# A change to a kernel

A Trainium2 kernel in Tile. Each change is traced through the code before it is run; then its result is given, and at the end why.

## The inputs

From the reference program:

~~~python
kernel_name = 'mk_gnn_preln_d1_gnn_r8_bad59f'
def setup_inputs(seed: int=0):
    np.random.seed(seed)
    _w = jnp.asarray
    def _rec_inputs():
        import jax
        import jax.numpy as jnp
        _gk = jax.random.key(seed)
        x = -0.0003713 + 1 * jax.random.normal(jax.random.fold_in(_gk, 1), (12500, 256), jnp.float32)
        src = jax.random.randint(jax.random.fold_in(_gk, 2), (200000,), 0, 12500, jnp.int32)
        dst = jnp.minimum((12500 * jax.random.uniform(jax.random.fold_in(_gk, 3), (200000,)) ** 2.0).astype(jnp.int32), 99999)
        _o = jnp.argsort(dst, stable=True)
        src = src[_o]
        dst = dst[_o]
        return (x, src, dst)
    x, src, dst = _rec_inputs()
    def _L0_gnn_setup():
        import jax, jax.numpy as jnp
        import numpy as np
        N, HID, HEADS = (6250, 256, 8)
        D = HID // HEADS
        E = 100000
        def _gnn_layer(x, edge_index, Wq, bq, Wk, bk, Wv, bv, Wskip, bskip, gamma, beta):
            n = x.shape[0]
            src, dst = (edge_index[0], edge_index[1])
            q = (x @ Wq + bq).reshape(n, HEADS, D)
            k = (x @ Wk + bk).reshape(n, HEADS, D)
            v = (x @ Wv + bv).reshape(n, HEADS, D)
            logits = jnp.einsum('ehd,ehd->eh', q[dst], k[src]) / jnp.sqrt(jnp.float32(D))
            seg_max = jax.ops.segment_max(logits, dst, num_segments=n)
            expv = jnp.exp(logits - seg_max[dst])
            denom = jax.ops.segment_sum(expv, dst, num_segments=n)
            attn = expv / denom[dst]
            agg = jax.ops.segment_sum(attn[:, :, None] * v[src], dst, num_segments=n)
            out = agg.reshape(n, HID) + (x @ Wskip + bskip)
            h = jax.nn.gelu(out, approximate=False)
            y = x + h
            mu = jnp.mean(y, axis=-1, keepdims=True)
            var = jnp.var(y, axis=-1, keepdims=True)
            return (y - mu) / jnp.sqrt(var + 1e-05) * gamma + beta
        key = jax.random.key(seed)
        ks = jax.random.split(key, 12)
        s = 0.02
        x = jax.random.normal(ks[0], (N, HID), dtype=jnp.float32)
        edge_index = jax.random.randint(ks[1], (2, E), 0, N, dtype=jnp.int64)
        Wq = jax.random.normal(ks[2], (HID, HID), dtype=jnp.float32) * s
        bq = jnp.zeros((HID,), dtype=jnp.float32)
        Wk = jax.random.normal(ks[3], (HID, HID), dtype=jnp.float32) * s
        bk = jnp.zeros((HID,), dtype=jnp.float32)
        Wv = jax.random.normal(ks[4], (HID, HID), dtype=jnp.float32) * s
        bv = jnp.zeros((HID,), dtype=jnp.float32)
        Wskip = jax.random.normal(ks[5], (HID, HID), dtype=jnp.float32) * s
        bskip = jnp.zeros((HID,), dtype=jnp.float32)
        gamma = jnp.ones((HID,), dtype=jnp.float32)
        beta = jnp.zeros((HID,), dtype=jnp.float32)
        return {'x': x, 'edge_index': edge_index, 'Wq': Wq, 'bq': bq, 'Wk': Wk, 'bk': bk, 'Wv': Wv, 'bv': bv, 'Wskip': Wskip, 'bskip': bskip, 'gamma': gamma, 'beta': beta}
    _L0_gnn_all = _L0_gnn_setup()
    _L0_gnn_in = {k: v for k, v in _L0_gnn_all.items() if k in ('Wq', 'bq', 'Wk', 'bk', 'Wv', 'bv', 'Wskip', 'bskip', 'gamma', 'beta')}
    del _L0_gnn_all
    return {'x': x, 'src': src, 'dst': dst, 'L0_gnn_Wq': _L0_gnn_in['Wq'], 'L0_gnn_bq': _L0_gnn_in['bq'], 'L0_gnn_Wk': _L0_gnn_in['Wk'], 'L0_gnn_bk': _L0_gnn_in['bk'], 'L0_gnn_Wv': _L0_gnn_in['Wv'], 'L0_gnn_bv': _L0_gnn_in['bv'], 'L0_gnn_Wskip': _L0_gnn_in['Wskip'], 'L0_gnn_bskip': _L0_gnn_in['bskip'], 'L0_gnn_gamma': _L0_gnn_in['gamma'], 'L0_gnn_beta': _L0_gnn_in['beta']}
~~~

## The kernel

This version passes the check below. Parts that the changes do not touch are left out, as marked.

~~~python
import math
from contextlib import ExitStack
import concourse.bass as bass
import concourse.tile as tile
from concourse import mybir
from concourse._compat import with_exitstack
from concourse.bass import ds
from concourse.masks import make_identity
F32 = mybir.dt.float32
BF16 = mybir.dt.bfloat16
I32 = mybir.dt.int32
AF = mybir.ActivationFunctionType
OP = mybir.AluOpType
AX = mybir.AxisListType
SP = mybir.EngineType.SP
PSUM = bass.MemoryType.PSUM
DRAM = bass.MemoryType.DRAM
P = 128
HEADS = 8
BIG = 1.0e38
OFF = 1 << 20
EPS = 1e-5
S = 8
K = 3
CH = K * P
WN = 64
NARROW = {0: 0, 2: 32, 1: 64, 3: 96}
WNN = 32
USED = {WNN: 30, WN: 60}
FIN_FIRST = 10
# ... lines 31 to 36 stand in the diff
@with_exitstack
def gnn_kernel(ctx: ExitStack, tc: tile.TileContext, x, src, dst, Wq, bq, Wk, bk, Wv, bv,
               Wskip, bskip, gamma, beta, out):
    nc = tc.nc
    N, HID = x.shape
    E = src.shape[0]
    D = HID // HEADS
    KC = HID // P
    SUMS = HEADS * (D + 1)
    KV = 2 * HID
    NBLK = N // P + 1
    NP = NBLK * P
    NB = next(n for n in (7, 6, 5, 4, 3, 2, 1) if NBLK % n == 0)
    assert HID % P == 0 and NP + P <= OFF and NBLK <= P and N > P
    dram = ctx.enter_context(tc.tile_pool(name="dram", bufs=1, space=DRAM))
    consts = ctx.enter_context(tc.tile_pool(name="consts", bufs=1))
    h_tab = dram.tile([NP + WN, HID], F32, name="h_tab")
    kv_tab = dram.tile([NP, KV], F32, name="kv_tab")
    ident = consts.tile([P, P], F32, name="ident")
    make_identity(nc, ident)
    w_s = consts.tile([P, KC, HID], F32, name="w_s")
    w_q = consts.tile([P, KC, HID], F32, name="w_q")
    one_row = consts.tile([3, P], BF16, name="one_row")
    b_q3 = consts.tile([3, 2, HID], BF16, name="b_q3")
    b_s3 = consts.tile([3, 2, HID], BF16, name="b_s3")
    nc.vector.memset(one_row, 1.0)
    gam = consts.tile([P, HID], F32, name="gam")
    b_o3 = consts.tile([3, 2, HID], BF16, name="b_o3")
    eps = consts.tile([P, 1], F32, name="eps")
    nc.vector.memset(eps, EPS)
    def weights(t, w):
        return nc.sync.dma_start(t, w.rearrange("(c p) n -> p c n", p=P))
    def rows(t, a):
        return nc.scalar.dma_start(t, bass.AP(tensor=a.tensor, offset=a.offset,
                                              ap=[[0, t.shape[0]], [1, HID]]))
    def pieces(b3, b, scale):
        with tc.tile_pool(name="pcs", bufs=1) as pool:
            left = pool.tile([3, 3, HID], F32, name="left")
            t = pool.tile([3, 3, HID], BF16, name="piece")
            own = pool.tile([3, 2], F32, name="piece_of")
            nc.gpsimd.iota(own, pattern=[[1, 2]], base=0, channel_multiplier=1,
                           allow_small_or_imprecise_dtypes=True)
            rows(left[:, 0, :], b)
            nc.vector.tensor_scalar(left[:, 0, :], left[:, 0, :], scale, None, op0=OP.mult)
            for i in range(3):
                nc.vector.tensor_copy(t[:, i, :], left[:, i, :])
                if i < 2:
                    nc.vector.tensor_tensor(left[:, i + 1, :], left[:, i, :], t[:, i, :],
                                            op=OP.subtract)
            nc.vector.tensor_scalar(own[:, 1:2], own[:, 0:1], 0.0, None, op0=OP.is_equal)
            nc.vector.tensor_scalar(left[:, 0, :], t[:, 0, :], own[:, 1:2], None, op0=OP.mult)
            for i in (1, 2):
                nc.vector.tensor_scalar(own[:, 1:2], own[:, 0:1], float(i), None,
                                        op0=OP.is_equal)
                nc.vector.scalar_tensor_tensor(left[:, 0, :], t[:, i, :], own[:, 1:2],
                                               left[:, 0, :], op0=OP.mult, op1=OP.add)
            for i in range(2):
                nc.vector.tensor_copy(b3[:, i, :], left[:, 0, :])
    def transposed(pool, psum, h):
        ps = psum.tile([P, KC, P], F32, name="ps_t")
        for c in range(KC):
            nc.tensor.transpose(ps[:, c, :], h[:, c * P:(c + 1) * P], ident)
        hT = pool.tile([P, KC, P], F32, name="hT")
        return hT, nc.scalar.copy(hT, ps)
    def norm_stats(pool, t, mean, rstd):
        n = t.shape[1]
        st = pool.tile([P, n, 6], F32, name="st")
        mv = pool.tile([P, n, 2], F32, name="mv")
        for b in range(n):
            nc.vector.bn_stats(st[:, b, :], t[:, b, :])
            nc.vector.bn_aggr(mv[:, b, :], st[:, b, :])
        nc.vector.tensor_copy(mean, mv[:, :, 0])
        nc.scalar.activation(rstd, mv[:, :, 1], AF.Sqrt, bias=eps)
        nc.vector.reciprocal(rstd, rstd)
    def project():
        last, turned, products = None, None, []
        def behind(ins, other):
            tc.add_manual_dep(ins.ins, other.ins.name, mybir.DependencyInfo(
                mybir.DependencyClass.NoSync, mybir.DependencyReason.DATA), reason="kept order")
        sizes = [1] * NBLK
# ... lines 117 to 119 left out
        with tc.tile_pool(name="proj_c", bufs=1) as cpool, \
# ... lines 121 to 138 left out
            for t, w in ((w_kv[:, :, :HID], Wk), (w_kv[:, :, HID:], Wv)):
                weights(t, w)
            x_in.append(load(starts[1], sizes[1]))
            for t, a in ((b_kv[:, :HID], bk), (b_kv[:, HID:], bv)):
                rows(t, a)
            def prepare(g):
                nonlocal last
                n = sizes[g]
                if g + 2 < len(sizes):
                    x_in.append(load(starts[g + 2], sizes[g + 2]))
# ... lines 149 to 171 left out
            for g, (b0, n) in enumerate(zip(starts, sizes)):
# ... lines 173 to 176 left out
                if g == 3:
                    for ins in [rows(gam, gamma)] + \
                            [weights(t, w) for t, w in ((w_q, Wq), (w_s, Wskip))]:
# ... lines 180 to 190 left out
                for b in range(n):
# ... lines 192 to 196 left out
                    products.append(ins)
# ... lines 198 to 204 left out
    def queries(q_tab):
        with tc.tile_pool(name="qry", bufs=2) as pool, \
                tc.tile_pool(name="qry_ps", bufs=2, space=PSUM) as psum:
            for b in range(NBLK):
# ... lines 209 to 217 left out
                nc.scalar.copy(q, ps)
                nc.sync.dma_start(q_tab[b * P:(b + 1) * P, :], q)
    def finish(pool, psum, n, xt, sums, weights, h, b_s, bet, o):
        den = pool.tile([P, n, HEADS], F32, name="den")
        nc.vector.tensor_scalar(den, weights, 1e-30, None, op0=OP.max)
# ... lines 223 to 246 left out
    NST = -(-(LEN + LEN // 128) // (CH - 1))
    KL = next(n for n in range(1, K + 1)
# ... lines 249 to 256 left out
    idx = pl.tile([P, S, K, NST], I32, name="idx")
# ... lines 258 to 331 left out
def make_plan(tc, pool, ep, psum, src, dst, N, LEN, NST, SLACK, NT, dram, ident, flag, idx, d0_row,
# ... lines 333 to 376 left out
    step = pool.tile([NST, 1], F32, name="step")
    nc.gpsimd.iota(step, pattern=[[0, 1]], base=0, channel_multiplier=STEP,
                   allow_small_or_imprecise_dtypes=True)
    at = pool.tile([NST, S], F32, name="at_f")
    nc.vector.tensor_scalar(at, begin[:, :S], step, None, op0=OP.add)
# ... lines 382 to 395 left out
    for s in range(S):
        ps = psum.tile([P, K, NST], F32, name="ps_i")
        for j in range(K):
            ins = nc.tensor.transpose(ps[:, j, :], sf[:, s, j * P:(j + 1) * P],
                                      ident[:NST, :NST])
            if j == 0:
                tc.add_manual_dep(
                    ins.ins, products[len(products) * (3 * S + s) // (6 * S)].ins.name,
                    mybir.DependencyInfo(mybir.DependencyClass.NoSync,
                                         mybir.DependencyReason.DATA), reason="kept order")
# ... lines 406 to 412 left out
    turn = pool.tile([NST, S], F32, name="turn")
    nc.vector.tensor_tensor(turn, df[:, :, CH - 1], last, op=OP.min)
    nc.vector.tensor_sub(turn, turn, d0)
# ... lines 416 to 420 left out
    line = pool.tile([1, 2, S], F32, name="line")
# ... lines 422 to 428 left out
    for i, w in enumerate((WNN, WN)):
# ... lines 430 to 504 left out
    ps = psum.tile([1, 3, P], F32, name="ps_w")
# ... lines 506 to 520 left out
    slot = pool.tile([NST, CH], F32, name="slot_n")
    nc.gpsimd.iota(slot, pattern=[[1, CH]], base=0, channel_multiplier=0,
                   allow_small_or_imprecise_dtypes=True)
# ... lines 524 to 532 left out
    for i, w in enumerate((WNN, WN)):
# ... lines 534 to 552 left out
    row(5, lambda t: nc.vector.tensor_tensor(t, dl, turn[:, :, None].to_broadcast([NST, S, CH]),
# ... lines 554 to 567 left out
    ps = psum.tile([2, P], F32, name="ps_w")
# ... lines 569 to 641 left out
def walk_streams(tc, N, HID, NST, KL, many, ident, idx, d0_row, slot_row, near, near_n, e_tab, pen_tab, h_tab,
                 kv_tab, table, x, out, w_q, w_s, one_row, b_q3, b_s3, b_o3, gam, eps):
    nc = tc.nc
    KV = kv_tab.shape[1]
# ... lines 646 to 653 left out
    def keep(ins):
        before = latest.get(ins.ins.engine)
        if before is not None:
            tc.add_manual_dep(ins.ins, before, mybir.DependencyInfo(
                mybir.DependencyClass.NoSync, mybir.DependencyReason.DATA), reason="kept order")
        latest[ins.ins.engine] = ins.ins.name
        return ins
# ... lines 661 to 664 left out
    class Pair:
# ... lines 666 to 676 left out
        def fetch(self):
# ... lines 678 to 680 left out
            for b, (node, row) in enumerate(zip(nodes, rows)):
# ... lines 682 to 689 left out
        def turn(self):
            ps = self.ps_h()
            for b in range(2):
                for c in range(KC):
                    self.keep(nc.tensor.transpose(ps[:, b, c, :], self.h[:, b, c * P:(c + 1) * P],
                                                  ident))
            self.hT = self.pool.tile([P, 2, KC, P], F32, name="hT")
            self.keep(nc.scalar.copy(self.hT, ps))
# ... lines 698 to 702 left out
        def skip(self):
            self.ps = self.ps_o()
            self.keep(nc.tensor.matmul(self.ps, one_row, b_s3, start=True, stop=False,
                                       skip_group_check=True))
            for b in range(2):
                for c in range(KC):
                    self.keep(nc.tensor.matmul(self.ps[:, b, :], self.hT[:, b, c, :], w_s[:, c, :],
                                               start=False, stop=False, skip_group_check=True))
        def add(self):
            for b in range(2):
                self.keep(nc.tensor.matmul(self.ps[:, b, :], ident, self.o[:, b, :], start=False,
                                           stop=True, skip_group_check=True))
# ... lines 715 to 725 left out
            self.rstd = self.pool.tile([P, 2], F32, name="rstd" + self.own, bufs=self.depth)
            self.keep(nc.scalar.activation(self.rstd, self.mv[:, :, 1], AF.Sqrt, bias=eps))
        def factors(self):
            self.nm = self.pool.tile([P, 2], F32, name="nm" + self.own, bufs=self.depth)
            self.keep(nc.vector.reciprocal(self.rstd, self.rstd))
            self.keep(nc.vector.scalar_tensor_tensor(self.nm, self.mv[:, :, 0], -1.0, self.rstd,
                                                     op0=OP.mult, op1=OP.mult))
        def normal(self):
            for b in range(2):
                self.keep(nc.scalar.activation(self.g[:, b, :], self.g[:, b, :], AF.Identity,
                                               scale=self.rstd[:, b:b + 1],
                                               bias=self.nm[:, b:b + 1]))
        def shifted(self):
            self.xb = hot_ps.tile([P, 2, HID], F32, name="ps_hot")
            self.keep(nc.tensor.matmul(self.xb, one_row, b_o3, start=True, stop=False,
                                       skip_group_check=True))
            for b in range(2):
                self.keep(nc.tensor.matmul(self.xb[:, b, :], ident, self.x[:, b, :], start=False,
                                           stop=True, skip_group_check=True))
        def scale(self):
            self.keep(nc.vector.tensor_mul(self.g, self.g,
                                           gam[:, None, :].to_broadcast([P, 2, HID])))
            self.keep(nc.vector.tensor_add(self.y, self.g, self.xb))
        def store(self, b):
            if b == 0 and not self.own:
                self.nodes = loaded(slot_row[0:1, self.m, 0:2], N - P)
            self.keep(nc.sync.dma_start(out[ds(self.nodes[b], P), :], self.y[:, b, :]))
    class Last(Pair):
        own, depth = "_l", 4
        def __init__(self, pool, m, room, ps_h, ps_o, keep):
            Pair.__init__(self, pool, m, ps_h, ps_o, keep)
            self.room = room
        def places(self):
            room = self.room
            self.sums = room[:, :2 * SUMS].rearrange("p (b d) -> p b d", b=2)
            self.x = room[:, 2 * SUMS:2 * SUMS + 2 * HID].rearrange("p (b d) -> p b d", b=2)
            self.h = room[:, 2 * SUMS + 2 * HID:2 * SUMS + 4 * HID].rearrange(
                "p (b d) -> p b d", b=2)
            self.o = self.g = self.sums[:, :, HEADS:]
            self.y = self.x
        def fetch_rows(self):
            self.places()
            self.nodes = loaded(slot_row[0:1, self.m, 0:2], N - P)
            for b, node in enumerate(self.nodes):
                self.keep(nc.sync.dma_start(self.x[:, b, :], x[ds(node, P), :]))
                self.keep(nc.sync.dma_start(self.h[:, b, :], h_tab[ds(node, P), :]))
        def find_sums(self):
            self.rows = loaded(slot_row[0:1, self.m, 2:4], S * NT - P)
        def fetch_sums(self):
            for b, row in enumerate(self.rows):
                self.keep(nc.sync.dma_start(self.sums[:, b, :], tab[ds(row, P), :]))
    rest = []
    with ExitStack() as es:
        def pool_of(name, bufs, **kw):
            return es.enter_context(tc.tile_pool(name=name, bufs=bufs, **kw))
        one = pool_of("wk1", 1)
        gath = pool_of("gath", 6)
        early = pool_of("early", 3)
        hold = pool_of("hold", 2)
        hot = pool_of("hot", 2)
        work = pool_of("work", 2)
        fin = pool_of("fin", 2)
        qe_ps = pool_of("qe_ps", 2, space=PSUM)
        hot_ps = pool_of("hot_ps", 2, space=PSUM)
        xt_ps = pool_of("xt_ps", 1, space=PSUM)
        ag_ps = pool_of("ag_ps", 1, space=PSUM)
        ones = one.tile([P, 1], F32, name="ones")
        nc.vector.memset(ones, 1.0)
        low0 = one.tile([SH, 1], F32, name="low0")
        nc.vector.memset(low0, -BIG)
        wden = []
        for i in range(2):
            t = one.tile([P, S, HEADS], F32, name=f"wden{i}")
            nc.vector.memset(t, 1.0)
            wden.append(t)
        def nodes(c):
            return loaded(d0_row[0:1, c * S:(c + 1) * S], N - 1)
        dummy = one.tile([1, 2], F32, name="dummy")
        nc.vector.memset(dummy, 1.0)
        def table_of(function):
# ... lines 806 to 811 stand in the diff
        def prefetch(c):
            g = step[c]
            g["et"] = early.tile([6 * S, CH], BF16, name="et")
            keep(nc.sync.dma_start(g["et"], e_tab[c]))
        def penalties(c):
            g = step[c]
            g["pen"] = early.tile([P, CH + 1], F32, name="pen", bufs=2)
            keep(nc.sync.dma_start(g["pen"], bass.AP(
                tensor=pen_tab.tensor, offset=pen_tab.offset + c * 2 * S * (CH + 1),
                ap=[[CH + 1, 2 * S], [0, HEADS], [1, CH + 1]])))
        def windows(c):
            hw = step[c]["hw"] = hold.tile([P, 3, HID], F32, name="hw")
            for s, node in enumerate(nodes(c)):
                i, at, w = where(s)
                keep(nc.sync.dma_start(hw[at:at + w, i, :], h_tab[ds(node, w), :]))
        def turn_windows(c, part):
            g = step[c]
            tiles = (range(1), range(1, 3))[part]
            ps = hot_ps.tile([P, 2, KC, P], F32, name="ps_hot")[:, :len(tiles)]
            for b, i in enumerate(tiles):
                for k in range(KC):
                    keep(nc.tensor.transpose(ps[:, b, k, :], g["hw"][:, i, k * P:(k + 1) * P],
                                             ident))
            g["hwT"] = hold.tile([P, 2, KC, P], F32, name="hwT", bufs=1)[:, :len(tiles)]
            keep(nc.scalar.copy(g["hwT"], ps))
        def queries(c, part):
            g = step[c]
            if part == 0:
                g["qw"] = hold.tile([P, 3, HID], F32, name="qw")
            tiles = (slice(0, 1), slice(1, 3))[part]
            n = tiles.stop - tiles.start
            ps = hot_ps.tile([P, 2, HID], F32, name="ps_hot")[:, :n]
            keep(nc.tensor.matmul(ps, one_row, b_q3[:, :n], start=True, stop=False,
                                  skip_group_check=True))
            for b in range(n):
                for k in range(KC):
                    keep(nc.tensor.matmul(ps[:, b, :], g["hwT"][:, b, k, :], w_q[:, k, :],
                                          start=False, stop=k == KC - 1, skip_group_check=True))
            keep(nc.scalar.copy(g["qw"][:, tiles, :], ps))
        def gather(c, j):
            t = gath.tile([P, S, KV], F32, name="kv")
            for s in range(S):
# ... lines 854 to 863 stand in the diff
            ps = hot_ps.tile([P, S * WN], F32, name="ps_hot")
            keep(nc.tensor.matmul(ps[:, :CH], near[:, i * P:(i + 1) * P], step[c]["et"],
                                  start=True, stop=True))
            keep(nc.scalar.activation(step[c]["to_e"][:, i, :], ps[:, :CH], AF.Relu, scale=-1.0,
                                      bias=ones))
        def hot_n(c, j):
            n = near_n.shape[1]
            if j == 0:
                step[c]["to_n"] = hot.tile([P, K, n], F32, name="to_n", bufs=1)
            ps = hot_ps.tile([P, S * WN], F32, name="ps_hot")[:, :n]
            keep(nc.tensor.matmul(ps, step[c]["et"][:, j * P:(j + 1) * P], near_n, start=True,
                                  stop=True))
            keep(nc.scalar.activation(step[c]["to_n"][:, j, :], ps, AF.Relu, scale=-1.0,
                                      bias=ones))
        def spread(c, j, half):
            g = step[c]
            ps = qe_ps.tile([P, 2, 2, HID], F32, name="ps_qe")
            for a in range(2):
                for b in range(2):
                    r = slice(b * WN, (b + 1) * WN)
                    keep(nc.tensor.matmul(ps[:, b, a, :],
                                          g["to_e"][r, 2 * half + a, j * P:(j + 1) * P],
                                          g["qw"][r, (half + a) * half, :], start=True, stop=True))
            g["qe", half] = ps
        def times(c, j, half):
            g = step[c]
            k = g["kv"][j][:, 4 * half:4 * half + 4, :HID].rearrange("p (a b) d -> p a b d", a=2)
            keep(nc.vector.tensor_tensor(k, g["qe", half].rearrange("p b a d -> p a b d"), k,
# ... lines 892 to 898 stand in the diff
                                             "p s (h d) -> p s h d", h=HEADS),
# ... lines 900 to 906 stand in the diff
                keep(nc.scalar.copy(g["xt"][:SH, 0:1],
                                    low0 if c == 0 else step[c - 1]["M"][:, CH - 1:]))
        def maxima(c):
            g = step[c]
            n = tiles_of(c) * P
            X, R, pen = g["xt"][:SH, :n], g["xt"][SH:, :n], g["pen"]
            M = g["M"] = work.tile([SH, CH], F32, name="M")[:, :n]
            W = g["W"] = work.tile([SH, CH], F32, name="W", bufs=1)[:, :n]
            keep(nc.vector.tensor_tensor_scan(R, pen[:SH, :n], X, -BIG, op0=OP.add, op1=OP.max))
            keep(nc.vector.tensor_tensor_scan(mirrored(M, 0, n), mirrored(pen[SH:, :], 1, n),
                                              mirrored(R, 0, n), -BIG, op0=OP.add, op1=OP.max))
            keep(nc.vector.tensor_tensor(W, X, M, op=OP.subtract))
            keep(nc.scalar.activation(W, W, AF.Exp))
        def turn_back(c):
            g = step[c]
            n = tiles_of(c)
            ps = g["xt"][:, :K * SH].rearrange("p (k n) -> p k n", k=K)
            for j in range(n):
                keep(nc.tensor.transpose(ps[:, j, :], g["W"][:, j * P:(j + 1) * P],
                                         ident[:SH, :SH]))
            g["w"] = work.tile([P, K, SH], F32, name="w", bufs=1)
            keep(nc.scalar.copy(g["w"][:, :n, :], ps[:, :n, :]))
# ... lines 929 to 938 stand in the diff
            wj = g["w"][:, j, :].rearrange("p (s h) -> p s h", s=S)
            keep(nc.vector.tensor_tensor(
                t[:, :, HEADS:].rearrange("p s (h d) -> p s h d", h=HEADS),
                wj[:, :, :, None].to_broadcast([P, S, HEADS, D]),
# ... lines 943 to 965 stand in the diff
            keep(nc.scalar.copy(g["sums"][:, i, :], ps))
            if c + 1 < NST:
                for s in streams:
                    at = where(s)[1]
                    keep(nc.scalar.copy(step[c + 1]["kv"][0][0:1, s, HID - HEADS:],
                                        ps[at:at + 1, :]))
            for s in streams:
# ... lines 973 to 978 stand in the diff
        assert all(len(ms) == 1 for c, ms in due.items() if c < NST)
        rest = due.get(NST - 1, []) + due.get(NST, [])
        extra = [m for m in rest if m >= SURE]
        rest = [m for m in rest if m < SURE]
        prefetch(0)
        penalties(0)
        windows(0)
# ... lines 986 to 992 stand in the diff
                prefetch(2)
        for i in range(S // 2):
            hot_e(0, i)
        for c in range(2):
            for part in range(2):
                turn_windows(c, part)
                queries(c, part)
# ... lines 1000 to 1012 stand in the diff
            turn(0, j)
        assert len(rest) <= 4
        lasts, banks = [], {}
        def room(i):
            if i % 2 == 0:
                room.tile = gath.tile([P, S, KV], F32, name="kv").rearrange("p s d -> p (s d)")
            half = S * KV // 2
            return room.tile[:, i % 2 * half:i % 2 * half + half]
        def bank(i):
            def get():
                if i % 2 == 0:
                    banks[i // 2] = qe_ps.tile([P, 2, 2, HID], F32, name="ps_qe")
                return banks[i // 2][:, i % 2]
            return get
        def last(i):
            if i < len(rest):
                lasts.append(Last(fin, rest[i], room(i),
                                  lambda: hot_ps.tile([P, 2, KC, P], F32, name="ps_hot"),
                                  bank(i), keep))
                lasts[i].fetch_rows()
        pair = before = None
        for c in range(NST - 1):
            pair_next = None
            if c in due:
                pair_next = Pair(fin, due[c][0],
                                 lambda: hot_ps.tile([P, 2, KC, P], F32, name="ps_hot"),
                                 lambda: ag_ps.tile([P, 2 * HID], F32, name="ps_a").rearrange(
                                     "p (b d) -> p b d", b=2),
# ... lines 1041 to 1069 stand in the diff
                before.store(0)
            if pair:
                pair.turn()
# ... lines 1073 to 1082 stand in the diff
                pair.divide()
            if pair_next:
                pair_next.fetch()
            if before:
                before.store(1)
            if c == NST - 2:
                for i in range(4):
                    last(i)
            if pair:
                pair.add()
            if c + 2 < NST:
# ... lines 1094 to 1100 stand in the diff
                queries(c + 2, 1)
# ... lines 1102 to 1122 stand in the diff
                    pair_next.skip()
            if pair:
                table_of(AF.Sqrt)
                pair.stats()
                pair.root()
                table_of(AF.Exp)
            if c == NST - 2:
                add_up(c, 2)
            before, pair = pair, pair_next
# ... lines 1132 to 1145 stand in the diff
            pair.divisors()
            pair.divide()
        if before:
# ... lines 1149 to 1155 stand in the diff
        if before:
            before.normal()
# ... lines 1158 to 1172 stand in the diff
            before.scale()
        for p in lasts:
            p.fetch_sums()
        if pair:
            pair.stats()
            pair.root()
            pair.factors()
            pair.normal()
            pair.shifted()
            pair.scale()
            table_of(AF.Gelu)
        for p in lasts[1:]:
            p.turn()
            p.skip()
        for p in (before, pair):
            if p:
                p.store(0)
                p.store(1)
        for p in lasts:
            p.divisors()
            p.divide()
            p.add()
            p.gelu()
        table_of(AF.Sqrt)
        for i in range(len(lasts) + 2):
            if i < len(lasts):
                lasts[i].stats()
                lasts[i].root()
            if 0 < i <= len(lasts):
                lasts[i - 1].factors()
                lasts[i - 1].normal()
                lasts[i - 1].shifted()
            if i > 1:
                lasts[i - 2].scale()
                lasts[i - 2].store(0)
                lasts[i - 2].store(1)
        if extra:
            with tc.If(many > 0):
                for m in extra:
                    p = Pair(fin, m, lambda: hot_ps.tile([P, 2, KC, P], F32, name="ps_hot"),
                             lambda: ag_ps.tile([P, 2 * HID], F32, name="ps_a").rearrange(
                                 "p (b d) -> p b d", b=2), lambda ins: ins)
                    for stage in (p.fetch, p.turn, p.skip, p.divisors, p.divide, p.add, p.gelu,
                                  p.stats, p.root, p.factors, p.normal, p.shifted, p.scale):
                        stage()
                    for b in range(2):
                        p.store(b)
def walk_partitions(tc, src, dst, N, NP, HID, ident, flag, q_tab, kv_tab, table, dram):
    nc = tc.nc
    E = src.shape[0]
    KV = kv_tab.shape[1]
    D = HID // HEADS
    SUMS = HID + HEADS
    ROW = SUMS + HEADS
    T = 8
    C = -(-E // (P * T)) * T
    NCHUNK = C // T
    NBLK = NP // P
    LASTROW = NP + P - 1
    SC = HEADS * (T + 1)
    sorted_d = dram.tile([P * C, 2], I32, name="sorted_d")
    walk = ExitStack()
    edge = walk.enter_context(tc.tile_pool(name="edge", bufs=1))
    dst_i = load_edges(nc, edge, dst, E, C, N, "dst_g")
    src_i = load_edges(nc, edge, src, E, C, 0, "src_g")
    with tc.tile_pool(name="zero", bufs=1) as pool:
        zero = pool.tile([P, 7, ROW], F32, name="zero_t")
        nc.vector.memset(zero, 0.0)
        for b0 in range(0, NBLK, 7):
            n = min(7, NBLK - b0)
            nc.scalar.dma_start(table[b0 * P:(b0 + n) * P, :].rearrange("(b p) d -> p b d", p=P),
                                zero[:, :n, :])
        first0 = pool.tile([P, ROW], F32, name="first0")
        nc.vector.memset(first0[:, :SUMS], 0.0)
        nc.vector.memset(first0[:, SUMS:], -BIG)
        nc.scalar.dma_start(table[NP:, :], first0)
    unsorted = nc.values_load(flag[0:1, 1:2], min_val=0, max_val=1)
    with tc.If(unsorted > 0):
        sort_edges(tc, src_i, dst_i, sorted_d, ident, NBLK)
    same = edge.tile([P, C], F32, name="same")
    slot = edge.tile([P, C], I32, name="slot")
# ... lines 1254 to 1271 left out
    for i in range(2):
        pen = edge.tile([P, SC + 1], F32, name=f"pen{i}")
        nc.vector.memset(pen, -BIG)
        PEN.append(pen)
    gath = walk.enter_context(tc.tile_pool(name="gath", bufs=3))
# ... lines 1277 to 1279 left out
    def gather(c):
        qt = gath.tile([P, T, HID], F32, name="qt")
        kvt = gath.tile([P, T, KV], F32, name="kvt")
        for j in range(T):
            t = c * T + j
            for o, tab, idx in ((qt, q_tab, dst_i), (kvt, kv_tab, src_i)):
                nc.gpsimd.indirect_dma_start(
                    out=o[:, j, :], out_offset=None, in_=tab[:, :],
                    in_offset=bass.IndirectOffsetOnAxis(ap=idx[:, t:t + 1], axis=0))
        loaded[c] = (qt, kvt)
    for c in range(min(2, NCHUNK)):
        gather(c)
    prev_m = prev_a = None
    scatters = []
    for c in range(NCHUNK):
        if c + 2 < NCHUNK:
            gather(c + 2)
        qt, kvt = loaded.pop(c)
        X = small.tile([P, HEADS, T + 1], F32, name="X")
        if c:
            nc.scalar.copy(X[:, :, 0], prev_m[:, :, T])
# ... lines 1301 to 1331 left out
        nc.scalar.copy(a4[:, :, :, D], w3)
        nc.scalar.copy(A[:, 1:, SUMS:], M[:, :, 1:].rearrange("p h t -> p t h"))
        for j in range(T):
# ... lines 1335 to 1337 left out
            if t < C - 1:
# ... lines 1339 to 1344 left out
                scatters.append(s)
        prev_m, prev_a = M, A
    with tc.tile_pool(name="mrg", bufs=1) as pool, \
# ... lines 1348 to 1357 left out
        ps = psum.tile([P, 2, P], F32, name="ps_lab")
# ... lines 1359 to 1387 left out
        step = pool.tile([P, P], F32, name="step")
        nc.gpsimd.iota(step, pattern=[[-1, P]], base=0, channel_multiplier=1,
                       allow_small_or_imprecise_dtypes=True)
        nc.vector.tensor_scalar(tri[:, 0], step, 0.0, None, op0=OP.is_gt)
        nc.vector.tensor_scalar(tri[:, 1], step, 0.0, None, op0=OP.is_ge)
        prior = pool.tile([P, 2], F32, name="prior")
        before = pool.tile([P, 2, P], F32, name="before")
# ... lines 1395 to 1398 left out
        where = pool.tile([P, 2], F32, name="where")
        nc.vector.scalar_tensor_tensor(where, prior, float(OFF), label, op0=OP.mult, op1=OP.add)
        where_i = pool.tile([P, 2], I32, name="where_i")
        nc.vector.tensor_copy(where_i, where)
# ... lines 1403 to 1414 left out
def sort_edges(tc, src_i, dst_i, sorted_d, ident, nblk):
    nc = tc.nc
    C = dst_i.shape[1]
    with tc.tile_pool(name="srt", bufs=1) as one, tc.tile_pool(name="srt2", bufs=2) as two, \
# ... lines 1419 to 1422 left out
        step = one.tile([P, P], F32, name="s_step")
        nc.gpsimd.iota(step, pattern=[[1, P]], base=0, channel_multiplier=-1,
                       allow_small_or_imprecise_dtypes=True)
        above = one.tile([P, P], F32, name="above")
        below = one.tile([P, P], F32, name="below")
        nc.vector.tensor_scalar(above, step, 0.0, None, op0=OP.is_gt)
        nc.vector.tensor_scalar(below, step, 0.0, None, op0=OP.is_lt)
# ... lines 1430 to 1456 left out
        ps_a = psum.tile([P, nblk], F32, name="ps_a")
        ps_b = psum.tile([P, nblk], F32, name="ps_b")
        nc.tensor.matmul(ps_a, above, base, start=True, stop=True)
# ... lines 1460 to 1466 left out
        with tc.For_i(0, C, 1) as i:
# ... lines 1468 to 1474 left out
            nc.scalar.copy(hlT, ps_t[:, 0, :])
# ... lines 1476 to 1484 left out
            at = two.tile([P, 1], I32, name="at")
# ... lines 1486 to 1499 left out
def kernel(**inputs):
# ... lines 1501 to 1507 left out
    for name in _INS:
        a = _np.ascontiguousarray(inputs[name])
        arrays[f"in_{name}_dram"] = a
        args.append(nc.dram_tensor(f"in_{name}_dram", a.shape, _mybir.dt.from_np(a.dtype),
                                   kind="ExternalInput").ap())
    args.append(nc.dram_tensor("out_0_dram", inputs['x'].shape, _mybir.dt.float32,
# ... lines 1514 to 1518 left out
~~~

## The check

Each version is built for the chip and then run in the instruction-level simulator with its race detector on. The run must end, and the outputs must be finite and agree with the reference within bounds. A version can fail by a data race, a semaphore race, a deadlock, NaN or inf, wrong values, a read of memory that it has not written, or a refusal by the build. The simulator fills memory that was never written with NaN and refuses most reads of bytes that still belong to an earlier tile. Tile gives a tile its slot at its first write; tiles of one tag take their slots in the order in which the code first writes them, while other ready work may be reordered; a deadlock over slots is found when the kernel is built.

## Change 1, to the kernel above

~~~diff
--- before.py
+++ after.py
@@ -31,6 +31,7 @@
 FIN_RATE = 39
 SURE = 50
 PAD = 127.0
+ORDER = (2, 0, 1)
 ROOM = 128
 NOWHERE = 96.0
 IN_RANGE = "every node's number in the tables made on the chip is clamped to the list of nodes"
@@ -806,6 +807,8 @@
             keep(nc.scalar.activation(dummy[:, 1:2], dummy[:, 0:1], function))
         def tiles_of(c):
             return KL if c == NST - 1 else K
+        def order(c):
+            return [j for j in ORDER if j < tiles_of(c)]
         step = [dict() for _ in range(NST + 3)]
         def where(s):
             return (0, NARROW[s], WNN) if s in NARROW else (s // 2 - 1, s % 2 * WN, WN)
@@ -854,10 +857,10 @@
                 nc.gpsimd.indirect_dma_start(
                     out=t[:, s, :], out_offset=None, in_=kv_tab[:, :],
                     in_offset=bass.IndirectOffsetOnAxis(ap=idx[:, s, j, c:c + 1], axis=0))
-            step[c].setdefault("kv", []).append(t)
-        def gather_next(c, j):
-            if c + 2 < NST and j < tiles_of(c + 2):
-                gather(c + 2, j)
+            step[c].setdefault("kv", {})[j] = t
+        def gather_next(c, n):
+            if c + 2 < NST and n < tiles_of(c + 2):
+                gather(c + 2, order(c + 2)[n])
         def hot_e(c, i):
             if i == 0:
                 step[c]["to_e"] = hot.tile([P, S // 2, CH], F32, name="to_e")
@@ -892,7 +895,7 @@
                                          op=OP.mult))
         def total(c, j):
             g = step[c]
-            if j == 0:
+            if j == order(c)[0]:
                 g["L"] = work.tile([P, K, SH], F32, name="L")
             keep(nc.vector.tensor_reduce(g["L"][:, j, :].rearrange("p (s h) -> p s h", s=S),
                                          g["kv"][j][:, :, :HID].rearrange(
@@ -900,7 +903,7 @@
                                          AX.X, OP.add))
         def turn(c, j):
             g = step[c]
-            if j == 0:
+            if j == order(c)[0]:
                 g["xt"] = xt_ps.tile([P, 512], F32, name="ps_x")
             keep(nc.tensor.transpose(g["xt"][:SH, j * P:(j + 1) * P], g["L"][:, j, :], ident))
             if j == 0:
@@ -929,10 +932,12 @@
         def weights(c):
             g = step[c]
             g["vw"] = [work.tile([P, S, SUMS], F32, name="vw", bufs=K) for _ in range(K)]
-            keep(nc.scalar.copy(wden[c % 2][0:1], g["kv"][0][0:1, :, HID - HEADS:HID]))
-            for j in range(1, tiles_of(c)):
-                keep(nc.scalar.copy(g["vw"][j][:, :, :HEADS],
-                                    g["w"][:, j, :].rearrange("p (s h) -> p s h", s=S)))
+            for j in order(c):
+                if j:
+                    keep(nc.scalar.copy(g["vw"][j][:, :, :HEADS],
+                                        g["w"][:, j, :].rearrange("p (s h) -> p s h", s=S)))
+        def carried(c):
+            keep(nc.scalar.copy(wden[c % 2][0:1], step[c]["kv"][0][0:1, :, HID - HEADS:HID]))
         def weigh(c, j):
             g = step[c]
             t = g["vw"][j]
@@ -943,23 +948,26 @@
                 g["kv"][j][:, :, HID:].rearrange("p s (h d) -> p s h d", h=HEADS), op=OP.mult))
             if j == 0:
                 keep(nc.vector.tensor_tensor(t[:, :, :HEADS], wj, wden[c % 2], op=OP.mult))
-        def add_up(c, i, tiles=range(K)):
+        def add_up_products(c, i, a=0, b=K):
             g = step[c]
+            tiles = order(c)
             streams = [s for s in range(S) if where(s)[0] == i]
-            if tiles[0] == 0:
+            if a == 0:
                 g["ps", i] = (hot_ps.tile([P, 2 * HID], F32, name="ps_hot")
                               if i == 1 or i == 2 and c > NST - 3 else
                               ag_ps.tile([P, 2 * HID], F32, name="ps_a"))[:, :SUMS]
             ps = g["ps", i]
-            for j in tiles:
+            for j in tiles[a:b]:
                 for s in streams:
                     _, at, w = where(s)
                     keep(nc.tensor.matmul(ps[at:at + w, :],
                                           g["to_n"][:, j, i * P + at:i * P + at + w],
-                                          g["vw"][j][:, s, :], start=j == 0,
-                                          stop=j == tiles_of(c) - 1, skip_group_check=True))
-            if tiles[-1] < tiles_of(c) - 1:
-                return
+                                          g["vw"][j][:, s, :], start=j == tiles[0],
+                                          stop=j == tiles[-1], skip_group_check=True))
+        def add_up_results(c, i):
+            g = step[c]
+            ps = g["ps", i]
+            streams = [s for s in range(S) if where(s)[0] == i]
             if i == 0:
                 g["sums"] = work.tile([P, 3, SUMS], F32, name="sums_w", bufs=1)
                 g["nodes"] = nodes(c)
@@ -973,6 +981,9 @@
                 _, at, w = where(s)
                 keep(nc.sync.dma_start(table[s, ds(g["nodes"][s], USED[w]), :],
                                        g["sums"][at + 1:at + 1 + USED[w], i, :]))
+        def add_up(c, i, a=0):
+            add_up_products(c, i, a)
+            add_up_results(c, i)
         due = {}
         for m in range(NPAIR):
             due.setdefault(min(NST, FIN_FIRST + m * FIN_RATE // 32), []).append(m)
@@ -986,7 +997,7 @@
         prefetch(1)
         penalties(1)
         for c in range(2):
-            for j in range(tiles_of(c)):
+            for j in order(c):
                 gather(c, j)
             if c == 0:
                 windows(1)
@@ -1000,13 +1011,13 @@
             if c == 0:
                 windows(2)
                 for half in range(2):
-                    spread(0, 0, half)
+                    spread(0, ORDER[0], half)
         for i in range(S // 2):
             hot_e(1, i)
-        for j in range(K - 1):
+        for j, after in zip(ORDER, ORDER[1:]):
             for half in range(2):
                 times(0, j, half)
-                spread(0, j + 1, half)
+                spread(0, after, half)
             total(0, j)
             if j == 0:
                 nc.vector.memset(step[0]["kv"][0][0:1, :, HID - HEADS:], 0.0)
@@ -1041,29 +1052,33 @@
                                  keep)
             if c + 3 < NST:
                 windows(c + 3)
+            now, then = ORDER, order(c + 1)
             for half in range(2):
-                times(c, K - 1, half)
-                spread(c + 1, 0, half)
-            total(c, K - 1)
-            turn(c, K - 1)
+                times(c, now[-1], half)
+                spread(c + 1, then[0], half)
+            total(c, now[-1])
+            turn(c, now[-1])
             if c:
-                weigh(c - 1, K - 1)
+                weigh(c - 1, now[-1])
                 gather_next(c - 1, K - 1)
             if before:
                 before.factors()
                 before.normal()
             if c + 2 < NST:
                 turn_windows(c + 2, 0)
-            if c:
-                add_up(c - 1, 0, range(K - 1, K))
-                add_up(c - 1, 1)
             maxima(c)
             if c:
+                add_up_products(c - 1, 0, K - 1)
+                add_up_products(c - 1, 1)
+            turn_back(c)
+            weights(c)
+            if c:
+                add_up_results(c - 1, 0)
+                add_up_results(c - 1, 1)
                 add_up(c - 1, 2)
-            turn_back(c)
             for j in range(K):
                 hot_n(c, j)
-            weights(c)
+            carried(c)
             if before:
                 before.shifted()
                 before.scale()
@@ -1073,10 +1088,10 @@
                 pair.divisors()
                 pair.skip()
             for half in range(2):
-                times(c + 1, 0, half)
-                spread(c + 1, 1, half)
-            total(c + 1, 0)
-            weigh(c, 0)
+                times(c + 1, then[0], half)
+                spread(c + 1, then[1], half)
+            total(c + 1, then[0])
+            weigh(c, now[0])
             gather_next(c, 0)
             if pair:
                 table_of(AF.Gelu)
@@ -1094,7 +1109,7 @@
                 queries(c + 2, 0)
             if pair:
                 pair.gelu()
-            turn(c + 1, 0)
+            turn(c + 1, then[0])
             if c + 2 < NST:
                 turn_windows(c + 2, 1)
                 hot_e(c + 2, 0)
@@ -1102,21 +1117,21 @@
                 for i in range(1, S // 2):
                     hot_e(c + 2, i)
             for half in range(2):
-                times(c + 1, 1, half)
-                if tiles_of(c + 1) == K:
-                    spread(c + 1, K - 1, half)
-            total(c + 1, 1)
-            turn(c + 1, 1)
-            weigh(c, 1)
+                times(c + 1, then[1], half)
+                if len(then) == K:
+                    spread(c + 1, then[-1], half)
+            total(c + 1, then[1])
+            turn(c + 1, then[1])
+            weigh(c, now[1])
             gather_next(c, 1)
-            add_up(c, 0, range(K - 1))
+            add_up_products(c, 0, 0, K - 1)
             if c + 2 < NST:
                 penalties(c + 2)
             if c + 3 < NST:
                 prefetch(c + 3)
             if c == NST - 2:
-                weigh(c, K - 1)
-                add_up(c, 0, range(K - 1, K))
+                weigh(c, now[-1])
+                add_up(c, 0, K - 1)
                 add_up(c, 1)
                 if pair_next:
                     pair_next.turn()
@@ -1132,14 +1147,15 @@
             if c > 1:
                 step[c - 2] = None
         c = NST - 1
-        for j in range(tiles_of(c)):
-            if tiles_of(c) == K and j < 2:
-                times(c, K - 1, j)
+        now = order(c)
+        for n, j in enumerate(now):
+            if len(now) == K and n < 2:
+                times(c, now[-1], n)
             hot_n(c, j)
-            if tiles_of(c) == K and j == 1:
-                total(c, K - 1)
-        if tiles_of(c) == K:
-            turn(c, K - 1)
+            if len(now) == K and n == 1:
+                total(c, now[-1])
+        if len(now) == K:
+            turn(c, now[-1])
         maxima(c)
         if pair:
             table_of(AF.Gelu)
@@ -1149,7 +1165,8 @@
             before.factors()
         turn_back(c)
         weights(c)
-        weigh(c, 0)
+        carried(c)
+        weigh(c, now[0])
         if pair:
             pair.add()
             pair.gelu()
@@ -1158,15 +1175,15 @@
             before.shifted()
         for p in lasts[:1]:
             p.turn()
-        for j in range(1, tiles_of(c) - 1):
+        for j in now[1:-1]:
             weigh(c, j)
         for i in range(3):
-            add_up(c, i, range(tiles_of(c) - 1))
-        weigh(c, tiles_of(c) - 1)
+            add_up_products(c, i, 0, len(now) - 1)
+        weigh(c, now[-1])
         for p in lasts:
             p.find_sums()
         for i in range(3):
-            add_up(c, i, range(tiles_of(c) - 1, tiles_of(c)))
+            add_up(c, i, len(now) - 1)
         for p in lasts[:1]:
             p.skip()
         if before:
~~~

### Trace

**Step 1. The hunks in order.**
- `ORDER = (2, 0, 1)` and `order(c)`: tile order inside a step.
- `gather`, `gather_next`: `kv` becomes a dict; tag `kv`, 6 slots in `gath`.
- `total`, `turn`: `L` and `xt` (tag `ps_x`, 1 bank) are made at `order(c)[0]`.
- `weights`: copies in order 2, 1 into `vw`; the `wden` copy moves to `carried`.
- `add_up` splits into `add_up_products` (PE, tags `ps_a` with 1 slot, `ps_hot` with 2) and `add_up_results` (ScalarE copies, stores). `start`/`stop` follow the order.
- Prologue: gathers, `spread`, `times`, `total`, `turn` in the new order.
- Main loop: `maxima(c)`, products 0 and 1 of c-1, `turn_back(c)`, `weights(c)`, results 0 and 1, then `add_up(c - 1, 2)`, `hot_n`, `carried(c)`.
- Rest of the loop and the tail: indices through `now` and `then`; split calls for the last step.

**Step 2. `kv` names and slots.** The gathers first write (0,2), (0,0), (0,1), (1,2), (1,0), (1,1), which fills six slots. In trip 0, `weigh(c, now[0])` is the last reader of kv(0)[2], then `gather_next(c, 0)` gathers (2,2). `weigh(c, now[1])` then frees kv(0)[0] before (2,0). In trip 1, `weigh(c - 1, now[-1])` frees kv(0)[1] before (2,1). Each gather follows the release that it needs.

**Step 3. Prologue.** `zip(ORDER, ORDER[1:])` gives (2,0), (0,1). `spread(0, ORDER[0], half)` fills `g["qe", half]` for tile 2; `times(0, 2, half)` reads it before `spread(0, 0, half)` replaces it. `total(0, 0)` precedes the memset of columns 248 and up in row 0, because the memset stands under `if j == 0`. `L` is made at j = 2, the first total. Names and data agree here.

**Step 4. `xt`.** `turn(c+1, 2)` makes the bank and writes columns 256:384. `turn(c+1, 0)` writes 0:128, then ScalarE copies M's last column to column 0. M(c) was made in `maxima(c)`, earlier in that trip. Does a later transposing write at columns 128:256 harm column 0? By the Trainium skill's PSUM page, `first_mm` clears bits, not data, so the copied value stays. `turn_back(c)` has read the previous `xt` before `turn(c+1, 2)` needs the single slot.

**Step 5. Accumulation flags.** With K = 3 and tiles [2, 0, 1], `add_up_products(c, 0, 0, 2)` starts at 2 and adds 0; the call with a = 2 adds 1 and stops. Streams 0 to 3 use partitions 0, 64, 32, 96 with width 32; streams 4/5 and 6/7 use 0 and 64 with width 64. Each start clears only its own quadrants, so no partial sum is lost. `if a == 0` allocates once.

**Step 6. Carry row.** `add_up_results(c-1, i)` for i = 0, 1, 2 writes kv(c)[0][0:1, s, 248:]. `carried(c)` stands after all three and before `weigh(c, 0)`, which reads `wden[c % 2]`. `total(c, 0)` was issued one trip earlier, so the products in 248:256 are already consumed. This closes by the position of `carried(c)`.

**Step 7. `vw` slots.** `weights(c)` calls `work.tile(..., name="vw", bufs=K)` three times, and K is 3, so the tag has three slots in all. In trip 0, vw(0)[2] and vw(0)[1] are first written by the copies in `weights(0)`, and vw(0)[0] by `weigh(0, 0)`. All three slots are held by step 0.

In trip 1, who still reads vw(0)? `add_up_products(0, 0, K - 1)` reads tile 1 for streams 0 to 3. `add_up_products(0, 1)` reads all three for streams 4 and 5. `add_up(0, 2)` reads all three for streams 6 and 7 through `g["vw"][j][:, s, :]`. That last call now stands after `weights(1)`; previously it stood before it.

So the first copy of `weights(1)`, into vw(1)[2], needs a fourth slot, or the release of a vw(0) tile. No vw(0) tile is released until its stream 6 and 7 matmuls are done.

**Step 8. Can the scheduler move those matmuls ahead of the copy?** The copy is on ScalarE and the matmuls are on PE, so no kept order links them directly. The PE chain before them is products 0, products 1 and the `turn_back(1)` transposes. Those transposes need W(1) from `maxima(1)`, which does not need the new `vw`. That alone would permit the move.

The matmuls also need their output tile. For c-1 = 0 and i = 2, the test `i == 1 or i == 2 and c > NST - 3` is false in this long walk: 25000 edges per stream at 383 per step gives NST near 66 (the line making LEN is not printed). The output is therefore `ag_ps.tile(..., name="ps_a")`, with `ag_ps = pool_of("ag_ps", 1, space=PSUM)`. Its one slot is held by `g["ps", 0]` of step 0, whose last reader is `keep(nc.scalar.copy(g["sums"][:, i, :], ps))` and the row copies in `add_up_results(0, 0)`.

Those copies are on ScalarE, through `keep`, after the copies of `weights(1)`, also through `keep`. `keep` adds a dependency on the engine's previous instruction, so the scheduler may not swap them.

**Step 9. The circle.** The vw(1)[2] copy waits for a vw(0) slot. That waits for the i = 2 matmuls of step 0. Those wait for `ps_a`. That waits for the ScalarE copies of `add_up_results(0, 0)`. Those wait, by kept order, for the vw(1)[2] copy. No timing breaks it, and no hunk raises `bufs=K` or gives `ps_a` a second slot.

**Step 10. Other places.** The `ps_hot` tile of i = 1 is held across `turn_back` and `weights`; between them no other `ps_hot` is requested, so it adds no circle. In the tail, `weights(NST-1)` comes after the last `add_up` of step NST-2, whose call on i = 2 stands inside the `c == NST - 2` block, so vw is free there. For KL = 2, `order` gives [0, 1] and `then[1]` exists. The tail's products for i = 0 and i = 1, 2 use `ps_a` and two `ps_hot` tiles, as the old split did. The left-out lines do not bear on the circle.

**Step 11. Weighing.** Data order, flags and the carry row hold on the printed lines. The cyclic wait over `vw` and `ps_a` arises in trip c = 1 on every schedule, and slot deadlocks are found when the kernel is built, ahead of any numerical result. The forecast is a deadlock.

Verdict before the run: it deadlocks (chance of passing: 4 in 100).

### Result

The version deadlocked.

~~~text
DeadlockException: Deadlock detected!
Tile ps_a_2766 (needed by I-2767, InstMatmult from kernel.py::963) is waiting for a slot of tag 'ps_a' (without tag= or offset=, a tile's tag is its name) of pool 'ag_ps' (bufs=1); all of that tag's slots are held by ps_a_2623.
Tile vw_2731 (needed by I-2732, InstTensorCopy from kernel.py::937) is waiting for a slot of tag 'vw' (without tag= or offset=, a tile's tag is its name) of pool 'work' (bufs=3); all of that tag's slots are held by vw_2490, vw_2491, vw_2492.
Tile kv_2804 (needed by I-2807, InstDMACopy from kernel.py::857) is waiting for a slot of tag 'kv' (without tag= or offset=, a tile's tag is its name) of pool 'gath' (bufs=6); all of that tag's slots are held by kv_2215, kv_2240, kv_2265, kv_2521, kv_2598, kv_2677.
If the tiles on a line above must be live at the same time, raise bufs= for their tag or give some of them another tag.
  line 1532, in kernel: with _tile.TileContext(nc) as tc:
~~~

## Trying a fix

Step 9 found this circle: vw_2731 waits for vw_2490 to vw_2492, and ps_a_2766 for ps_a_2623. The `kv` line likely follows from the stalled `weigh`. The stream 6 and 7 products need another bank ahead of `weights(c)`; `ps_hot` supplies it without enlarging a pool.

~~~diff
--- before.py
+++ after.py
@@ -955,5 +955,5 @@
             if a == 0:
                 g["ps", i] = (hot_ps.tile([P, 2 * HID], F32, name="ps_hot")
-                              if i == 1 or i == 2 and c > NST - 3 else
+                              if i else
                               ag_ps.tile([P, 2 * HID], F32, name="ps_a"))[:, :SUMS]
             ps = g["ps", i]
@@ -1071,4 +1071,5 @@
                 add_up_products(c - 1, 0, K - 1)
                 add_up_products(c - 1, 1)
+                add_up_products(c - 1, 2)
             turn_back(c)
             weights(c)
@@ -1076,5 +1077,5 @@
                 add_up_results(c - 1, 0)
                 add_up_results(c - 1, 1)
-                add_up(c - 1, 2)
+                add_up_results(c - 1, 2)
             for j in range(K):
                 hot_n(c, j)
~~~

All readers of the old `vw` now precede `weights(c)` and need none of the later result copies. The new risk is that both `ps_hot` slots stay held until those copies. The preceding `turn_windows` copy releases its slot first, and the next printed request, in `hot_n`, comes after both results. No memory total grows and `to_n` keeps its order. A hidden later fault remains possible, but a pass is likely. Chance of passing: 85 in 100.

The patched version passed the check.

The run confirms that the slot circle is gone and that the outputs agree within the check's bounds; the patched version was not run on a chip. The patch cures the fault for the check. It gives up room: both `ps_hot` slots stay held through `turn_back(c)` and `weights(c)`, and the i = 2 products now precede the `turn_back(c)` transposes in the kept PE order. The three hunks were not tested apart. On the printed code the other bank alone already opens the circle, because by step 8 nothing but `ps_a` holds the i = 2 products back. The move without that bank would keep the circle, so the products need not stand ahead of `weights(c)` for the cure.

## Why change 1 failed

The deciding rule comes from the note on slots in the check and from the code: a tile waits at its first write for a slot of its tag, and `keep` forbids an engine to pass over that wait. An instruction that frees a slot therefore must not be queued behind a first write that, directly or through other engines, depends on that slot. The first kernel was protected because the whole of `add_up(c - 1, 2)` stood before `weights(c)`, with the copies of the i = 0 sums ahead of both.

On a chip. The build stops while the instructions are being ordered, so no program exists and nothing reaches a chip.

The trace in hindsight. Steps 7 to 9 decided the case, and they hold: step 7 counted the slots and their readers, and step 8 found which output tile the i = 2 matmuls take and what ScalarE's kept order does. Step 8's NST near 66 recounts (25195 / 383 rounds up to 66), but it rests on the left-out line for LEN. Step 2 found no slot circle in `kv` itself, and the third line of the message fits a wait downstream of `vw`. The passing run of the patched version supports steps 3 to 6 and 10 on tile order, flags, carry row and tail, as far as the check reaches; in the patched version two `ps_hot` tiles are held where step 10 had one.

To carry over. When a software-pipelined step is split or reordered under a kept engine order, check each first write of a tag whose slots are all in use: list the last readers of the old tiles, what output slot those readers need, and whether those readers, or the instruction that frees that output slot, are queued behind that same first write.
